# A change to a kernel

A Trainium2 kernel in raw Bass. Each change is traced through the code before it is run; then its result is given, and at the end why.

## The inputs

From the reference program:

~~~python
kernel_name = 'mk_gnn_resnorm_d1_gnn_r32_f2fc92'
~~~

The reference program's inputs, by name, type and shape:

~~~text
x: float32 [3125, 160]
src: int32 [103125]
dst: int32 [103125]
edge_attr_4: float32 [103125, 4]
edge_attr_64: float32 [103125, 64]
node_vec1: float32 [3125, 1]
L0_gnn_lin1_ws: float32 [64, 64]
L0_gnn_lin1_wv: float32 [32, 32]
L0_gnn_fc_w1: float32 [64, 64]
L0_gnn_fc_w2: float32 [64, 224]
L0_gnn_sc_ws: float32 [64, 96]
L0_gnn_sc_wv: float32 [32, 32]
L0_gnn_lin2_ws: float32 [96, 96]
L0_gnn_lin2_wv: float32 [128, 32]
~~~

## The kernel

This version passes the check below.

~~~python
import math
import numpy as np
import concourse.bass as bass
from concourse import mybir
from concourse.alu_op_type import AluOpType as ALU
F32 = mybir.dt.float32
I32 = mybir.dt.int32
ACT = mybir.ActivationFunctionType
AX = mybir.AxisListType
P = 128
S_CH, V_CH = 64, 32
FEAT = S_CH + 3 * V_CH
HID = 64
W_COLS = 2 * S_CH + 3 * V_CH
O_S = 96
O_ALL = O_S + 3 * V_CH
COMP = 4
WINDOW = 32
PROD = 2 * S_CH + 9 * V_CH
TILES = 7
UNIT = TILES * P
STEPS = [(0, 1), (2, 3), (4, 5), (6,)]
GROUPS = [(ab, ts) for ts in STEPS for ab in (0, 1)]
NG = len(GROUPS)
ORDER = [(ab, t) for ab, ts in GROUPS for t in ts]
SLOTS = len(ORDER)
FIRST = [sum(len(ts) for _, ts in GROUPS[:g]) for g in range(NG)]
HALF = FIRST[4]
HALF_COLS = 4 * P
C_W1 = 0
C_W2 = C_W1 + P
C_L1S = C_W2 + W_COLS
C_L1V = C_L1S + S_CH
C_SCS = C_L1V + 3 * V_CH
C_SCV = C_SCS + O_S
C_A = C_SCV + 3 * V_CH
C_V = C_A + P
C_C = C_V + 3 * O_ALL
W_PACK = C_C + V_CH
CROSS = [(0, 2, -1, 1), (1, 0, -1, 2), (1, 2, 1, 0), (2, 0, 1, 1), (0, 1, 1, 2), (2, 1, -1, 0)]
def build(nc, xs_d, xv_d, x_d, src_d, dst_tiles_d, dst_units_d, attr_d, edges_d, node_d, weights_d, out_d, n_nodes):
    node_tiles = math.ceil((n_nodes + 1) / P)
    NN = node_tiles * P
    n_units = dst_units_d.shape[0]
    pairs = n_units // 2
    last_base = NN - WINDOW
    last_rows = n_nodes - (node_tiles - 1) * P
    max_passes = math.ceil((n_nodes + 1) / WINDOW)
    assert n_nodes <= last_base and 0 < last_rows <= P
    sb = lambda name, shape, dt=F32: nc.alloc_sbuf_tensor(name, shape, dt)
    sem = nc.alloc_semaphore
    weights = sb("weights", [P, W_PACK])
    cross_neg = sb("cross_neg", [3 * V_CH, V_CH])
    node_attr = sb("node_attr", [P, node_tiles])
    attr = sb("attr", [P, pairs * SLOTS * COMP])
    rel = sb("rel", [P, pairs * SLOTS])
    dst_tiles = sb("dst_tiles", [P, pairs * SLOTS], I32)
    dst_units = sb("dst_units", [n_units, UNIT], I32)
    edges = sb("edges", [P, UNIT])
    index = [sb("index0", [P, HALF], I32), sb("index1", [P, SLOTS - HALF], I32)]
    ident = sb("ident", [P, P])
    ones = sb("ones", [P, P])
    iota = sb("iota", [P, WINDOW])
    window_step = sb("window_step", [P, 1])
    sums_a = sb("sums_a", [P, 3 * NN])
    sums_v = sb("sums_v", [3 * V_CH, 6 * NN])
    lo = sb("lo", [n_units, 1])
    hi = sb("hi", [n_units, 1])
    span = sb("span", [n_units, 1], I32)
    span_windows = sb("span_windows", [n_units, 1], I32)
    passes = sb("passes", [n_units, 1])
    diag = sb("diag", [n_units, 2 * n_units])
    unit_rows = sb("unit_rows", [P, 2 * n_units])
    pair_passes = sb("pair_passes", [P, pairs])
    total = sb("total", [P, 1])
    base_i = sb("base_i", [P, n_units], I32)
    passes_i = sb("passes_i", [P, pairs + 1], I32)
    ARENA = 2 * NN + node_tiles * FEAT
    arena = sb("arena", [P, ARENA])
    xs = arena[0:S_CH, 0:NN]
    xv = arena[0:3 * V_CH, NN:2 * NN]
    h_all = arena[:, 2 * NN:].rearrange("p (i c) -> p i c", c=FEAT)
    at = [0]
    def cut(n):
        at[0] += n
        assert at[0] <= ARENA
        return arena[:, at[0] - n:at[0]]
    products = cut(4 * 2 * PROD).rearrange("p (g t c) -> p g t c", g=4, t=2)
    selector = cut(SLOTS * P)
    gathered = cut(SLOTS * FEAT).rearrange("p (j c) -> p j c", c=FEAT)
    sums_sb = cut(2 * PROD).rearrange("p (u c) -> p u c", u=2)
    hidden = cut(UNIT)
    onehot = cut(HALF * WINDOW)
    y_all = h_all
    small = sb("small", [P, 2 * O_S + 2 * FEAT + 2 * 6])
    gate_sb = small[:, 0:2 * O_S].rearrange("p (s c) -> p s c", s=2)
    stage_y = small[:, 2 * O_S:2 * O_S + 2 * FEAT].rearrange("p (s c) -> p s c", s=2)
    bn = small[:, 2 * O_S + 2 * FEAT:].rearrange("p (s c) -> p s c", s=2)
    moments = sb("moments", [P, node_tiles * 2])
    rstd = sb("rstd", [P, node_tiles])
    banks = [nc.alloc_psum_tensor(f"bank{i}", [P, 512], F32) for i in range(8)]
    w_ps = banks[0:4]
    sums_ps = banks[4:6]
    turned_ps = banks[6]
    hidden_ps = banks[7]
    turned = turned_ps[:, :]
    table = nc.dram_tensor("h_table", [NN, FEAT], F32, kind="Internal").ap()
    s_weights = sem("weights_loaded")
    s_nodes = sem("node_attr_loaded")
    s_x = [sem(f"x_loaded{i}") for i in range(2)]
    s_dstu = sem("dst_units_loaded")
    s_dstt = sem("dst_tiles_loaded")
    s_attr = sem("attr_loaded")
    s_const = sem("constants_made")
    s_const_step = sem("constant_steps")
    s_lin1 = sem("lin1_scaled")
    s_out_w = sem("output_weights_scaled")
    s_h_mm = sem("h_multiplied")
    s_h_sb = sem("h_scaled")
    s_table = sem("table_stored")
    s_diag = sem("unit_diagonals_made")
    s_rows = sem("unit_rows_multiplied")
    s_ctl = sem("loop_counts_ready")
    s_chain = sem("vector_step_done")
    s_rel = sem("window_moved")
    s_edges = sem("edges_loaded")
    s_index = [sem("index0_loaded"), sem("index1_loaded")]
    s_gather = [sem(f"tile{j}_gathered") for j in range(SLOTS)]
    s_slot = sem("gather_slots_free")
    s_hid_mm = sem("hidden_multiplied")
    s_hid = sem("hidden_ready")
    s_w = sem("mlp_weights_ready")
    s_prod = sem("products_ready")
    s_onehot = sem("onehot_ready")
    s_sel = sem("selector_ready")
    s_agg = sem("group_summed")
    s_copied = [sem("sums_a_copied"), sem("sums_b_copied")]
    s_turned = sem("sums_transposed")
    s_added = sem("sums_added")
    s_zeroed = sem("accumulators_zeroed")
    s_xr = sem("x_rows_loaded")
    s_fin = sem("output_multiplied")
    s_gate = sem("gate_ready")
    s_yv = sem("residual_ready")
    s_mom = sem("moments_ready")
    s_std = sem("std_ready")
    s_norm = sem("rows_normalised")
    s_out = sem("output_stored")
    def w_of(rows, col, n):
        return weights[rows[0]:rows[1], col:col + n]
    def passes_of(eng, v):
        return eng.value_load(passes_i[0:1, bass.ds(v, 1)], min_val=1, max_val=max_passes)
    def counted(eng, reg):
        return eng.snap(reg, min_val=0, max_val=pairs * max_passes)
    X_SPLIT = (0, 13 * P, NN)
    with nc.Block() as block:
        @block.sync
        def _(sp):
            sp.dma_start(weights[:, :], weights_d).then_inc(s_weights, 16)
            sp.dma_start(dst_units[:, :], dst_units_d).then_inc(s_dstu, 16)
            for k in range(2):
                a, b = X_SPLIT[k:k + 2]
                sp.dma_start(xs[:, a:b], xs_d[:, a:b]).then_inc(s_x[k], 16)
                sp.dma_start(xv[:, a:b], xv_d[:, a:b]).then_inc(s_x[k], 16)
            sp.dma_start(attr[:, :], attr_d).then_inc(s_attr, 16)
            for a, b in ((0, 9), (9, 17), (17, node_tiles)):
                sp.wait_ge(s_h_sb, b)
                sp.dma_start(table[a * P:b * P, :].rearrange("(i p) c -> p i c", p=P),
                             h_all[:, a:b, :]).then_inc(s_table, 16)
            sp.wait_ge(s_ctl, 1)
            with sp.register("sync_iteration") as reg:
                sp.reg_mov(reg, 0)
                with sp.Fori(0, pairs) as v:
                    n = passes_of(sp, v)
                    with sp.Fori(0, n):
                        it = counted(sp, reg)
                        sp.wait_ge(s_hid_mm, it * 2)
                        sp.dma_start(edges[:, :], edges_d[bass.ds(v, 1), :, :].rearrange("a p n -> (a p) n"))\
                          .then_inc(s_edges, 16)
                        for half, (a, b) in enumerate(((0, HALF), (HALF, SLOTS))):
                            for j in range(a, b):
                                sp.wait_ge(s_gather[j], it * 16)
                            sp.dma_start(index[half][:, :],
                                         src_d[bass.ds(v, 1), :, a:b].rearrange("a p n -> (a p) n"))\
                              .then_inc(s_index[half], 16)
                        sp.reg_add(reg, reg, 1)
                it = counted(sp, reg)
                sp.wait_ge(s_hid_mm, it * 2)
                sp.dma_start(edges[:, :], edges_d[pairs - 1, :, :]).then_inc(s_edges, 16)
                sp.wait_ge(s_added, it * 2 + 2)
                sp.dma_start(xs, xs_d).then_inc(s_x[0], 16)
                sp.dma_start(xv, xv_d).then_inc(s_x[1], 16)
            full = node_tiles - 1
            sp.dma_start(y_all[:, 0:full, :], x_d[0:full * P, :].rearrange("(i p) c -> p i c", p=P))\
              .then_inc(s_xr, 16)
            sp.dma_start(y_all[0:last_rows, full, :], x_d[full * P:n_nodes, :]).then_inc(s_xr, 16)
            for a, b in ((0, 8), (8, 16), (16, full)):
                sp.wait_ge(s_norm, b)
                sp.dma_start(out_d[a * P:b * P, :].rearrange("(i p) c -> p i c", p=P), y_all[:, a:b, :])\
                  .then_inc(s_out, 16)
            sp.wait_ge(s_norm, node_tiles)
            sp.dma_start(out_d[full * P:n_nodes, :], y_all[0:last_rows, full, :]).then_inc(s_out, 16)
            sp.wait_ge(s_out, 4 * 16)
        @block.gpsimd
        def _(pool):
            pool.memset(ones[:, :], 1.0).then_inc(s_const, 1)
            pool.memset(ident[:, :], 0.0).then_inc(s_const_step, 1)
            pool.wait_ge(s_const_step, 1)
            pool.affine_select(out=ident[:, :], in_=ident[:, :], compare_op=ALU.not_equal, fill=1.0, base=0,
                               pattern=[[-1, P]], channel_multiplier=1).then_inc(s_const, 1)
            pool.iota(iota[:, :], pattern=[[1, WINDOW]], base=0, channel_multiplier=0,
                      allow_small_or_imprecise_dtypes=True).then_inc(s_const, 1)
            pool.memset(sums_v[:, :], 0.0).then_inc(s_zeroed, 1)
            pool.wait_ge(s_table, 3 * 16)
            pool.wait_ge(s_ctl, 1)
            with pool.register("pool_iteration") as reg:
                pool.reg_mov(reg, 0)
                with pool.Fori(0, pairs) as v:
                    n = passes_of(pool, v)
                    with pool.Fori(0, n):
                        it = counted(pool, reg)
                        for g, (ab, ts) in enumerate(GROUPS):
                            if g % 4 == 0:
                                pool.wait_ge(s_index[g // 4], it * 16 + 16)
                            pool.wait_ge(s_prod, it * NG + (g + 1))
                            pool.sem_inc(s_slot, 1)
                            for j in range(FIRST[g], FIRST[g] + len(ts)):
                                col = j - (g // 4) * HALF
                                pool.wait_ge(s_table, 3 * 16)
                                pool.indirect_dma_start(
                                    out=gathered[:, j, :], out_offset=None, in_=table,
                                    in_offset=bass.IndirectOffsetOnAxis(ap=index[g // 4][:, col:col + 1], axis=0))\
                                    .then_inc(s_gather[j], 16)
                        pool.reg_add(reg, reg, 1)
        @block.scalar
        def _(act):
            act.dma_start(node_attr[:, :], node_d).then_inc(s_nodes, 16)
            act.dma_start(dst_tiles[:, :], dst_tiles_d).then_inc(s_dstt, 16)
            act.wait_ge(s_nodes, 16)
            for i in range(node_tiles):
                act.wait_ge(s_h_mm, i + 1)
                nc.scalar.activation(h_all[:, i, :], w_ps[i % 4][:, 0:FEAT], ACT.Copy, scale=node_attr[:, i:i + 1])\
                  .then_inc(s_h_sb, 1)
            def silu(k, half, first):
                a, b = ((0, HALF_COLS), (HALF_COLS, UNIT))[half]
                act.wait_ge(s_hid_mm, k * 2 + (half + 1))
                if not first:
                    act.wait_ge(s_w, (k - 1) * NG + 4 * (half + 1))
                nc.scalar.activation(hidden[:, a:b], hidden_ps[:, 0:b - a], ACT.Silu, scale=1 / math.sqrt(HID))\
                  .then_inc(s_hid, 1)
            act.wait_ge(s_table, 3 * 16)
            silu(0, 0, True)
            silu(0, 1, True)
            act.wait_ge(s_ctl, 1)
            n_it = act.value_load(passes_i[0:1, pairs:pairs + 1], min_val=pairs, max_val=pairs * max_passes)
            with act.Fori(0, n_it) as it:
                silu(it + 1, 0, False)
                silu(it + 1, 1, False)
                for u in (0, 1):
                    act.wait_ge(s_agg, it * NG + (2 * NG - 1 + u))
                    act.wait_ge(s_turned, it * 2 + (u + 1))
                    nc.scalar.activation(sums_sb[:, u, :], sums_ps[u][:, 0:PROD], ACT.Copy)\
                      .then_inc(s_copied[u], 1)
            for i in range(node_tiles):
                rows = last_rows if i == node_tiles - 1 else P
                act.wait_ge(s_fin, i + 1)
                if i >= 2:
                    act.wait_ge(s_yv, i - 1)
                nc.scalar.activation(gate_sb[0:rows, i % 2, :], w_ps[i % 4][0:rows, 0:O_S], ACT.Sigmoid,
                                     scale=node_attr[0:rows, i:i + 1]).then_inc(s_gate, 1)
            act.wait_ge(s_mom, node_tiles + 1)
            nc.scalar.activation(rstd[:, :], rstd[:, :], ACT.Sqrt).then_inc(s_std, 1)
        @block.vector
        def _(dve):
            chain = [0]
            def link(ins):
                chain[0] += 1
                ins.then_inc(s_chain, 1)
                dve.wait_ge(s_chain, chain[0])
            def scale(rows, col, n, by):
                w = w_of(rows, col, n)
                return nc.vector.tensor_scalar(w, w, by, None, ALU.mult)
            dve.sem_inc(s_prod, NG)
            dve.wait_ge(s_weights, 16)
            scale((0, S_CH), C_L1S, S_CH, 1 / math.sqrt(S_CH))
            scale((0, 3 * V_CH), C_L1V, 3 * V_CH, 1 / math.sqrt(V_CH)).then_inc(s_lin1, 1)
            dve.wait_ge(s_dstu, 16)
            nc.vector.tensor_reduce(lo[:, :], dst_units[:, :], AX.X, ALU.min)
            link(nc.vector.tensor_reduce(hi[:, :], dst_units[:, :], AX.X, ALU.max))
            link(nc.vector.tensor_tensor(span[:, :], hi[:, :], lo[:, :], ALU.subtract))
            link(nc.vector.tensor_scalar(span_windows[:, :], span[:, :], int(math.log2(WINDOW)), None,
                                         ALU.logical_shift_right))
            link(nc.vector.tensor_scalar(passes[:, :], span_windows[:, :], 1.0, None, ALU.add))
            dve.wait_ge(s_const, 3)
            eye = ident[0:n_units, 0:n_units]
            nc.vector.tensor_scalar(diag[:, 0:n_units], eye, lo[:, 0:1], None, ALU.mult)
            nc.vector.tensor_scalar(diag[:, n_units:], eye, passes[:, 0:1], None, ALU.mult).then_inc(s_diag, 1)
            dve.wait_ge(s_rows, 1)
            link(nc.vector.tensor_copy(unit_rows[:, :], hidden_ps[:, 0:2 * n_units]))
            by_pair = unit_rows[:, n_units:].rearrange("p (v u) -> p v u", u=2)
            link(nc.vector.tensor_tensor(pair_passes[:, :], by_pair[:, :, 0], by_pair[:, :, 1], ALU.max))
            link(nc.vector.tensor_reduce(total[:, :], pair_passes[:, :], AX.X, ALU.add))
            nc.vector.tensor_copy(base_i[:, :], unit_rows[:, 0:n_units])
            nc.vector.tensor_copy(passes_i[:, 0:pairs], pair_passes[:, :])
            link(nc.vector.tensor_copy(passes_i[:, pairs:], total[:, :]))
            dve.sem_inc(s_ctl, 1)
            dve.wait_ge(s_dstt, 16)
            rel_v = rel[:, :].rearrange("p (v j) -> p v j", j=SLOTS)
            dst_v = dst_tiles[:, :].rearrange("p (v j) -> p v j", j=SLOTS)
            starts = unit_rows[:, 0:n_units].rearrange("p (v u) -> p v u", u=2)
            for u in (0, 1):
                quads = slice(0, 12)
                r = rel_v[:, :, quads].rearrange("p v (q u t) -> p v q u t", u=2, t=2)[:, :, :, u, :]
                d = dst_v[:, :, quads].rearrange("p v (q u t) -> p v q u t", u=2, t=2)[:, :, :, u, :]
                m = starts[:, :, u:u + 1].rearrange("p v (a b) -> p v a b", b=1).to_broadcast([P, pairs, 3, 2])
                nc.vector.tensor_tensor(r, d, m, ALU.subtract)
            link(nc.vector.tensor_tensor(rel_v[:, :, 12:14], dst_v[:, :, 12:14], starts, ALU.subtract))
            dve.sem_inc(s_rel, 1)
            c = 1 / math.sqrt(HID) / math.sqrt(16.0)
            scale((0, S_CH), C_SCS, O_S, 1 / math.sqrt(S_CH))
            scale((0, 3 * V_CH), C_SCV, 3 * V_CH, 1 / math.sqrt(V_CH))
            scale((0, S_CH), C_A, P, c / math.sqrt(96.0))
            scale((S_CH, P), C_A, P, c / math.sqrt(128.0))
            scale((0, V_CH), C_V, 3 * O_ALL, c / math.sqrt(128.0))
            scale((V_CH, 2 * V_CH), C_V, 3 * O_ALL, c / math.sqrt(96.0) / math.sqrt(3.0))
            rows = (2 * V_CH, 3 * V_CH)
            c3 = c / math.sqrt(128.0) / math.sqrt(2.0)
            for s in range(3):
                scale(rows, C_V + s * O_ALL, O_ALL, CROSS[s][2] * c3)
            nc.vector.tensor_scalar(cross_neg[:, :], w_of((0, 3 * V_CH), C_C, V_CH), -c3, None, ALU.mult)
            link(nc.vector.memset(window_step[:, :], float(WINDOW)))
            scale(rows, C_C, V_CH, c3).then_inc(s_out_w, 1)
            nc.vector.memset(sums_a[:, :], 0.0).then_inc(s_zeroed, 1)
            dve.wait_ge(s_table, 3 * 16)
            nc.vector.memset(sums_sb[:, 0, :], 0.0).then_inc(s_copied[0], 1)
            nc.vector.memset(sums_sb[:, 1, :], 0.0).then_inc(s_copied[1], 1)
            dve.wait_ge(s_attr, 16)
            dve.wait_ge(s_zeroed, 2)
            def multiply(it, g):
                ab, ts = GROUPS[g]
                n, j0 = len(ts), FIRST[g]
                w = w_ps[g % 4]
                dve.wait_ge(s_w, it * NG + (g + 1))
                dve.wait_ge(s_agg, it * NG + (g + 5))
                for k in range(n):
                    dve.wait_ge(s_gather[j0 + k], it * 16 + 16)
                wv = w[:, 0:n * W_COLS].rearrange("p (t c) -> p t c", t=n)
                es = gathered[:, j0:j0 + n, 0:S_CH].rearrange("p t (a c) -> p t a c", a=1)\
                    .to_broadcast([P, n, 2, S_CH])
                nc.vector.tensor_tensor(
                    products[:, g % 4, 0:n, 0:2 * S_CH].rearrange("p t (a c) -> p t a c", a=2),
                    wv[:, :, 0:2 * S_CH].rearrange("p t (a c) -> p t a c", a=2), es, ALU.mult)
                for k in range(n):
                    kinds = wv[:, k, 2 * S_CH:].rearrange("p (i a c) -> p i a c", i=1, a=3)\
                        .to_broadcast([P, 3, 3, V_CH])
                    ev = gathered[:, j0 + k, S_CH:].rearrange("p (i a c) -> p i a c", i=3, a=1)\
                        .to_broadcast([P, 3, 3, V_CH])
                    last = nc.vector.tensor_tensor(
                        products[:, g % 4, k, 2 * S_CH:].rearrange("p (i a c) -> p i a c", i=3, a=3),
                        kinds, ev, ALU.mult)
                last.then_inc(s_prod, 1)
            def select(it, v, half):
                a, b = ((0, HALF), (HALF, SLOTS))[half]
                n = b - a
                hot = onehot[:, 0:n * WINDOW].rearrange("p (j n) -> p j n", n=WINDOW)
                r = rel[:, bass.ds(v * SLOTS + a, n)].rearrange("p (j n) -> p j n", n=1).to_broadcast([P, n, WINDOW])
                io = iota[:, :].rearrange("p (j n) -> p j n", j=1).to_broadcast([P, n, WINDOW])
                dve.wait_ge(s_rel, it + 1)
                nc.vector.tensor_tensor(hot, io, r, ALU.is_equal).then_inc(s_onehot, 1)
                dve.wait_ge(s_onehot, it * 2 + (half + 1))
                dve.wait_ge(s_agg, it * NG + 4 * (half + 1))
                e = attr[:, bass.ds((v * SLOTS + a) * COMP, n * COMP)].rearrange("p (j k n) -> p j k n", k=COMP, n=1)\
                    .to_broadcast([P, n, COMP, WINDOW])
                nc.vector.tensor_tensor(
                    selector[:, a * P:b * P].rearrange("p (j k n) -> p j k n", k=COMP, n=WINDOW),
                    hot.rearrange("p j (k n) -> p j k n", k=1).to_broadcast([P, n, COMP, WINDOW]), e, ALU.mult)\
                    .then_inc(s_sel, 1)
            def add_sums(it, u, base):
                dve.wait_ge(s_turned, it * 2 + (u + 1))
                dve.wait_ge(s_added, it * 2 + u)
                def add(tensor, r0, r1, s0, n_sets, off, stride):
                    ps = bass.AP(turned_ps, r0 * 512 + off, [[512, r1 - r0], [stride, n_sets], [1, WINDOW]])
                    acc = tensor[r0:r1, s0 * NN:(s0 + n_sets) * NN].rearrange("p (s n) -> p s n", n=NN)\
                        [:, :, bass.ds(base, WINDOW)]
                    return nc.vector.tensor_tensor(acc, ps, acc, ALU.add)
                add(sums_a, 0, S_CH, 0, 1, 0, P)
                add(sums_a, S_CH, P, 0, 3, WINDOW, WINDOW)
                add(sums_v, 0, V_CH, 0, 3, P, P)
                add(sums_v, V_CH, 2 * V_CH, 0, 3, P + WINDOW, P + WINDOW)
                add(sums_v, 2 * V_CH, 3 * V_CH, 0, 4, P + 3 * WINDOW, 2 * WINDOW)
                add(sums_v, 2 * V_CH, 3 * V_CH, 4, 2, P + 2 * WINDOW, 2 * P).then_inc(s_added, 1)
            with dve.register("vector_iteration") as reg, dve.register("start_a") as reg_a, \
                    dve.register("start_b") as reg_b, dve.register("before_a") as old_a, \
                    dve.register("before_b") as old_b, dve.register("clamped") as tmp:
                dve.reg_mov(reg, 0)
                dve.reg_mov(old_a, 0)
                dve.reg_mov(old_b, 0)
                at_node = lambda r: dve.snap(r, min_val=0, max_val=last_base)
                with dve.Fori(0, pairs) as v:
                    n = passes_of(dve, v)
                    dve.reg_mov(reg_a, dve.value_load(base_i[0:1, bass.ds(v * 2, 1)], min_val=0, max_val=n_nodes))
                    dve.reg_mov(reg_b, dve.value_load(base_i[0:1, bass.ds(v * 2 + 1, 1)], min_val=0,
                                                      max_val=n_nodes))
                    with dve.Fori(0, n):
                        it = counted(dve, reg)
                        multiply(it, 0)
                        select(it, v, 0)
                        multiply(it, 1)
                        add_sums(it, 0, at_node(old_a))
                        multiply(it, 2)
                        multiply(it, 3)
                        select(it, v, 1)
                        r = rel[:, bass.ds(v * SLOTS, SLOTS)]
                        nc.vector.tensor_scalar(r, r, -float(WINDOW), None, ALU.add).then_inc(s_rel, 1)
                        multiply(it, 4)
                        add_sums(it, 1, at_node(old_b))
                        multiply(it, 5)
                        multiply(it, 6)
                        multiply(it, 7)
                        for start, old in ((reg_a, old_a), (reg_b, old_b)):
                            dve.reg_alu(old, start, last_base, ALU.min)
                            dve.reg_add(start, start, WINDOW)
                        dve.reg_add(reg, reg, 1)
                it = counted(dve, reg)
                add_sums(it, 0, at_node(old_a))
                add_sums(it, 1, at_node(old_b))
            dve.wait_ge(s_xr, 32)
            for i in range(node_tiles):
                rows = last_rows if i == node_tiles - 1 else P
                a = node_attr[0:rows, i:i + 1]
                o = w_ps[i % 4]
                gate = gate_sb[0:rows, i % 2, :]
                t = stage_y[0:rows, i % 2, :]
                dve.wait_ge(s_gate, i + 1)
                nc.vector.scalar_tensor_tensor(out=t[:, 0:S_CH], in0=o[0:rows, 0:S_CH], scalar=a,
                                               in1=gate[:, 0:S_CH], op0=ALU.mult, op1=ALU.mult)
                link(nc.vector.scalar_tensor_tensor(
                    out=t[:, S_CH:].rearrange("p (d k) -> p k d", k=3),
                    in0=o[0:rows, O_S:O_ALL].rearrange("p (k d) -> p k d", k=3), scalar=a,
                    in1=gate[:, S_CH:].rearrange("p (k d) -> p k d", k=1).to_broadcast([rows, 3, V_CH]),
                    op0=ALU.mult, op1=ALU.mult))
                y = y_all[0:rows, i, :]
                nc.vector.tensor_tensor(y, y, t, ALU.add).then_inc(s_yv, 1)
                dve.wait_ge(s_yv, i + 1)
                link(nc.vector.bn_stats(bn[0:rows, i % 2, :], y))
                nc.vector.bn_aggr(moments[0:rows, 2 * i:2 * i + 2], bn[0:rows, i % 2, :]).then_inc(s_mom, 1)
            dve.wait_ge(s_mom, node_tiles)
            full = node_tiles - 1
            variance = moments[:, :].rearrange("p (i m) -> p i m", m=2)[:, :, 1]
            link(nc.vector.memset(rstd[:, :], 1.0))
            nc.vector.tensor_scalar(rstd[:, 0:full], variance[:, 0:full], 1e-5, None, ALU.add)
            nc.vector.tensor_scalar(rstd[0:last_rows, full:], variance[0:last_rows, full:], 1e-5, None, ALU.add)\
              .then_inc(s_mom, 1)
            dve.wait_ge(s_std, 1)
            link(nc.vector.reciprocal(rstd[:, :], rstd[:, :]))
            for i in range(node_tiles):
                rows = last_rows if i == node_tiles - 1 else P
                y = y_all[0:rows, i, :]
                nc.vector.tensor_scalar(y, y, moments[0:rows, 2 * i:2 * i + 1], rstd[0:rows, i:i + 1],
                                        ALU.subtract, ALU.mult).then_inc(s_norm, 1)
        @block.tensor
        def _(pe):
            pe.sem_inc(s_agg, NG)
            pe.wait_ge(s_lin1, 1)
            for i in range(node_tiles):
                n0 = i * P
                if n0 in X_SPLIT:
                    pe.wait_ge(s_x[X_SPLIT.index(n0)], 32)
                if i >= 4:
                    pe.wait_ge(s_h_sb, i - 3)
                o = w_ps[i % 4]
                nc.tensor.matmul(o[:, 0:S_CH], xs[:, n0:n0 + P], w_of((0, S_CH), C_L1S, S_CH), start=True, stop=True)
                nc.tensor.matmul(o[:, S_CH:FEAT], xv[:, n0:n0 + P], w_of((0, 3 * V_CH), C_L1V, 3 * V_CH),
                                 start=True, stop=True).then_inc(s_h_mm, 1)
            pe.wait_ge(s_diag, 1)
            nc.tensor.matmul(hidden_ps[:, 0:2 * n_units], ones[0:n_units, :], diag[:, :], start=True, stop=True)\
              .then_inc(s_rows, 1)
            def hidden_half(k, half):
                a, b = ((0, HALF_COLS), (HALF_COLS, UNIT))[half]
                if half == 0:
                    pe.wait_ge(s_edges, k * 16 + 16)
                pe.wait_ge(s_hid, k * 2 + half)
                nc.tensor.matmul(hidden_ps[:, 0:b - a], w_of((0, P), C_W1, P), edges[:, a:b], start=True, stop=True)\
                  .then_inc(s_hid_mm, 1)
            def mlp(it, g):
                ab, ts = GROUPS[g]
                r0 = ab * HID
                pe.wait_ge(s_hid, it * 2 + (1 + g // 4))
                pe.wait_ge(s_prod, it * NG + (g + 5))
                for k, t in enumerate(ts):
                    last = nc.tensor.matmul(w_ps[g % 4][:, k * W_COLS:(k + 1) * W_COLS],
                                            hidden[r0:r0 + HID, t * P:(t + 1) * P],
                                            w_of((r0, r0 + HID), C_W2, W_COLS), start=True, stop=True)
                last.then_inc(s_w, 1)
            def sum_group(it, g):
                ab, ts = GROUPS[g]
                if g % 4 == 0:
                    pe.wait_ge(s_sel, it * 2 + (1 + g // 4))
                if g < 2:
                    pe.wait_ge(s_copied[ab], it + 1)
                pe.wait_ge(s_prod, it * NG + (NG + g + 1))
                for k, t in enumerate(ts):
                    j = FIRST[g] + k
                    last = nc.tensor.matmul(sums_ps[ab][:, 0:PROD], selector[:, j * P:(j + 1) * P],
                                            products[:, g % 4, k, :], start=(t == 0), stop=(t == TILES - 1))
                last.then_inc(s_agg, 1)
            def turn(it, u):
                pe.wait_ge(s_copied[u], it + 1)
                pe.wait_ge(s_added, it * 2 + u)
                nc.tensor.transpose(turned[:, 0:P], sums_sb[:, u, 0:2 * S_CH], ident[:, :])
                for i in range(3):
                    c0 = 2 * S_CH + i * 3 * V_CH
                    last = nc.tensor.transpose(turned[0:3 * V_CH, (i + 1) * P:(i + 2) * P],
                                               sums_sb[:, u, c0:c0 + 3 * V_CH], ident[:, :])
                last.then_inc(s_turned, 1)
            pe.wait_ge(s_ctl, 1)
            hidden_half(0, 0)
            hidden_half(0, 1)
            mlp(0, 0)
            mlp(0, 1)
            n_it = pe.value_load(passes_i[0:1, pairs:pairs + 1], min_val=pairs, max_val=pairs * max_passes)
            with pe.Fori(0, n_it) as it:
                mlp(it, 2)
                mlp(it, 3)
                sum_group(it, 0)
                sum_group(it, 1)
                turn(it, 0)
                mlp(it, 4)
                mlp(it, 5)
                sum_group(it, 2)
                sum_group(it, 3)
                turn(it, 1)
                mlp(it, 6)
                mlp(it, 7)
                hidden_half(it + 1, 0)
                sum_group(it, 4)
                hidden_half(it + 1, 1)
                sum_group(it, 5)
                mlp(it + 1, 0)
                mlp(it + 1, 1)
                sum_group(it, 6)
                sum_group(it, 7)
            turn(n_it, 0)
            turn(n_it, 1)
            pe.wait_ge(s_added, n_it * 2 + 2)
            pe.wait_ge(s_out_w, 1)
            pe.wait_ge(s_x[0], 48)
            pe.wait_ge(s_x[1], 48)
            for i in range(node_tiles):
                if i >= 4:
                    pe.wait_ge(s_yv, i - 3)
                o = w_ps[i % 4]
                n0 = i * P
                terms = [(xs[:, n0:n0 + P], w_of((0, S_CH), C_SCS, O_S), 0),
                         (xv[:, n0:n0 + P], w_of((0, 3 * V_CH), C_SCV, 3 * V_CH), O_S),
                         (sums_a[:, n0:n0 + P], w_of((0, P), C_A, P), 0)]
                for s in (1, 2):
                    terms.append((sums_a[:, s * NN + n0:s * NN + n0 + P], w_of((0, P), C_A + O_S, V_CH),
                                  O_S + s * V_CH))
                for s in range(3):
                    terms.append((sums_v[:, s * NN + n0:s * NN + n0 + P],
                                  w_of((0, 3 * V_CH), C_V + s * O_ALL, O_ALL), 0))
                for s in range(3, 6):
                    _, _, sign, k = CROSS[s]
                    terms.append((sums_v[:, s * NN + n0:s * NN + n0 + P],
                                  w_of((0, 3 * V_CH), C_C, V_CH) if sign > 0 else cross_neg[:, :], O_S + k * V_CH))
                for n, (lhs, rhs, col) in enumerate(terms):
                    last = nc.tensor.matmul(o[:, col:col + rhs.shape[1]], lhs, rhs, start=(n == 0),
                                            stop=(n == len(terms) - 1), skip_group_check=True)
                last.then_inc(s_fin, 1)
def kernel(x, src, dst, edge_attr_4, edge_attr_64, node_vec1, L0_gnn_lin1_ws, L0_gnn_lin1_wv, L0_gnn_fc_w1,
           L0_gnn_fc_w2, L0_gnn_sc_ws, L0_gnn_sc_wv, L0_gnn_lin2_ws, L0_gnn_lin2_wv):
    import concourse.bacc as bacc
    from concourse.bass_utils import run_bass_kernel_spmd
    arr = lambda a: np.ascontiguousarray(a)
    x, src, dst, e4, e64, a = map(arr, (x, src, dst, edge_attr_4, edge_attr_64, node_vec1))
    w1, w2 = arr(L0_gnn_fc_w1), arr(L0_gnn_fc_w2)
    l1s, l1v, scs, scv = map(arr, (L0_gnn_lin1_ws, L0_gnn_lin1_wv, L0_gnn_sc_ws, L0_gnn_sc_wv))
    l2s, l2v = map(arr, (L0_gnn_lin2_ws, L0_gnn_lin2_wv))
    n, e = x.shape[0], src.shape[0]
    tiles = math.ceil((n + 1) / P)
    NN = tiles * P
    pairs = math.ceil(e / (2 * UNIT))
    e_pad = pairs * 2 * UNIT
    def padded(v, fill=0):
        out = np.full((e_pad,) + v.shape[1:], fill, v.dtype)
        out[:e] = v
        return out
    def by_tile(v):
        v = v.reshape((pairs, 2, TILES, P) + v.shape[1:])
        v = np.stack([v[:, ab, t] for ab, t in ORDER], axis=1)
        return np.ascontiguousarray(np.swapaxes(v, 1, 2))
    src_t = by_tile(padded(src))
    dst_p = padded(dst, n)
    dst_t = np.ascontiguousarray(by_tile(dst_p).transpose(1, 0, 2)).reshape(P, pairs * SLOTS)
    attr_t = np.ascontiguousarray(by_tile(padded(e4)).transpose(1, 0, 2, 3)).reshape(P, pairs * SLOTS * COMP)
    edges = np.ascontiguousarray(padded(e64).reshape(pairs, 2, UNIT, HID).transpose(0, 1, 3, 2))\
        .reshape(pairs, 2 * HID, UNIT)
    xs = np.zeros((S_CH, NN), x.dtype)
    xs[:, :n] = x[:, :S_CH].T
    xv = np.zeros((3 * V_CH, NN), x.dtype)
    xv[:, :n] = x[:, S_CH:].reshape(n, V_CH, 3).transpose(2, 1, 0).reshape(3 * V_CH, n)
    node = np.zeros((NN,), a.dtype)
    node[:n] = a[:, 0]
    node = np.ascontiguousarray(node.reshape(tiles, P).T)
    w = np.zeros((P, W_PACK), w1.dtype)
    for u in (0, 1):
        w[u * HID:(u + 1) * HID, C_W1 + u * HID:C_W1 + (u + 1) * HID] = w1
        w[u * HID:(u + 1) * HID, C_W2:C_W2 + W_COLS] = w2
    w[:S_CH, C_L1S:C_L1S + S_CH] = l1s
    w[:S_CH, C_SCS:C_SCS + O_S] = scs
    w[:S_CH, C_A:C_A + O_S] = l2s[:S_CH]
    w[S_CH:, C_A + O_S:C_A + P] = l2v[:S_CH]
    for i in range(3):
        rows = slice(i * V_CH, (i + 1) * V_CH)
        w[rows, C_L1V + i * V_CH:C_L1V + (i + 1) * V_CH] = l1v
        w[rows, C_SCV + i * V_CH:C_SCV + (i + 1) * V_CH] = scv
        c = C_V + i * O_ALL
        w[0:V_CH, c + O_S + i * V_CH:c + O_S + (i + 1) * V_CH] = l2v[S_CH:S_CH + V_CH]
        w[V_CH:2 * V_CH, c:c + O_S] = l2s[S_CH:]
        k = CROSS[i][3]
        w[2 * V_CH:3 * V_CH, c + O_S + k * V_CH:c + O_S + (k + 1) * V_CH] = l2v[S_CH + V_CH:]
    w[2 * V_CH:3 * V_CH, C_C:] = l2v[S_CH + V_CH:]
    arrays = {"xs": xs, "xv": xv, "x": x, "src": src_t, "dst_tiles": dst_t,
              "dst_units": dst_p.reshape(pairs * 2, UNIT), "attr": attr_t, "edges": edges, "node": node, "weights": w}
    nc = bacc.Bacc("TRN2", target_bir_lowering=False, num_devices=1)
    args = [nc.dram_tensor(f"{k}_dram", v.shape, mybir.dt.from_np(v.dtype), kind="ExternalInput").ap()
            for k, v in arrays.items()]
    out = nc.dram_tensor("out_dram", x.shape, F32, kind="ExternalOutput").ap()
    build(nc, *args, out, n)
    r = run_bass_kernel_spmd(nc, [{f"{k}_dram": v for k, v in arrays.items()}], core_ids=[0])
    return r.results[0]["out_dram"]
~~~

## The check

Each version is built for the chip and then run in the instruction-level simulator with its race detector on. The run must end, and the outputs must be finite and agree with the reference within bounds. A version can fail by a data race, a semaphore race, a deadlock, NaN or inf, wrong values, a read of memory that it has not written, or a refusal by the build. The simulator fills memory that was never written with NaN and refuses most reads of bytes that still belong to an earlier tile.

## Change 1, to the kernel above

~~~diff
--- before.py
+++ after.py
@@ -125,6 +125,7 @@
     s_rel = sem("window_moved")
     s_edges = sem("edges_loaded")
     s_index = [sem("index0_loaded"), sem("index1_loaded")]
+    s_index_read = [sem("index0_read"), sem("index1_read")]
     s_gather = [sem(f"tile{j}_gathered") for j in range(SLOTS)]
     s_slot = sem("gather_slots_free")
     s_hid_mm = sem("hidden_multiplied")
@@ -174,20 +175,19 @@
                     n = passes_of(sp, v)
                     with sp.Fori(0, n):
                         it = counted(sp, reg)
-                        sp.wait_ge(s_hid_mm, it * 2)
+                        sp.wait_ge(s_hid_mm, it * 2 + 2)
                         sp.dma_start(edges[:, :], edges_d[bass.ds(v, 1), :, :].rearrange("a p n -> (a p) n"))\
                           .then_inc(s_edges, 16)
                         for half, (a, b) in enumerate(((0, HALF), (HALF, SLOTS))):
-                            for j in range(a, b):
-                                sp.wait_ge(s_gather[j], it * 16)
+                            sp.wait_ge(s_index_read[half], it + 1)
                             sp.dma_start(index[half][:, :],
                                          src_d[bass.ds(v, 1), :, a:b].rearrange("a p n -> (a p) n"))\
                               .then_inc(s_index[half], 16)
                         sp.reg_add(reg, reg, 1)
                 it = counted(sp, reg)
-                sp.wait_ge(s_hid_mm, it * 2)
+                sp.wait_ge(s_hid_mm, it * 2 + 2)
                 sp.dma_start(edges[:, :], edges_d[pairs - 1, :, :]).then_inc(s_edges, 16)
-                sp.wait_ge(s_added, it * 2 + 2)
+                sp.wait_ge(s_added, it * 2 + 4)
                 sp.dma_start(xs, xs_d).then_inc(s_x[0], 16)
                 sp.dma_start(xv, xv_d).then_inc(s_x[1], 16)
             full = node_tiles - 1
@@ -211,7 +211,8 @@
             pool.iota(iota[:, :], pattern=[[1, WINDOW]], base=0, channel_multiplier=0,
                       allow_small_or_imprecise_dtypes=True).then_inc(s_const, 1)
             pool.memset(sums_v[:, :], 0.0).then_inc(s_zeroed, 1)
-            pool.wait_ge(s_table, 3 * 16)
+            pool.sem_inc(s_index_read[0], 1)
+            pool.sem_inc(s_index_read[1], 1)
             pool.wait_ge(s_ctl, 1)
             with pool.register("pool_iteration") as reg:
                 pool.reg_mov(reg, 0)
@@ -229,7 +230,8 @@
                                 pool.wait_ge(s_table, 3 * 16)
                                 pool.indirect_dma_start(
                                     out=gathered[:, j, :], out_offset=None, in_=table,
-                                    in_offset=bass.IndirectOffsetOnAxis(ap=index[g // 4][:, col:col + 1], axis=0))\
+                                    in_offset=bass.IndirectOffsetOnAxis(ap=index[g // 4][:, col:col + 1], axis=0),
+                                    engine_sem=s_index_read[g // 4] if j in (HALF - 1, SLOTS - 1) else None)\
                                     .then_inc(s_gather[j], 16)
                         pool.reg_add(reg, reg, 1)
         @block.scalar
@@ -243,7 +245,7 @@
                   .then_inc(s_h_sb, 1)
             def silu(k, half, first):
                 a, b = ((0, HALF_COLS), (HALF_COLS, UNIT))[half]
-                act.wait_ge(s_hid_mm, k * 2 + (half + 1))
+                act.wait_ge(s_hid_mm, k * 2 + (half + 3))
                 if not first:
                     act.wait_ge(s_w, (k - 1) * NG + 4 * (half + 1))
                 nc.scalar.activation(hidden[:, a:b], hidden_ps[:, 0:b - a], ACT.Silu, scale=1 / math.sqrt(HID))\
@@ -281,6 +283,7 @@
                 w = w_of(rows, col, n)
                 return nc.vector.tensor_scalar(w, w, by, None, ALU.mult)
             dve.sem_inc(s_prod, NG)
+            dve.sem_inc(s_added, 2)
             dve.wait_ge(s_weights, 16)
             scale((0, S_CH), C_L1S, S_CH, 1 / math.sqrt(S_CH))
             scale((0, 3 * V_CH), C_L1V, 3 * V_CH, 1 / math.sqrt(V_CH)).then_inc(s_lin1, 1)
@@ -377,7 +380,7 @@
                     .then_inc(s_sel, 1)
             def add_sums(it, u, base):
                 dve.wait_ge(s_turned, it * 2 + (u + 1))
-                dve.wait_ge(s_added, it * 2 + u)
+                dve.wait_ge(s_added, it * 2 + (u + 2))
                 def add(tensor, r0, r1, s0, n_sets, off, stride):
                     ps = bass.AP(turned_ps, r0 * 512 + off, [[512, r1 - r0], [stride, n_sets], [1, WINDOW]])
                     acc = tensor[r0:r1, s0 * NN:(s0 + n_sets) * NN].rearrange("p (s n) -> p s n", n=NN)\
@@ -461,6 +464,7 @@
         @block.tensor
         def _(pe):
             pe.sem_inc(s_agg, NG)
+            pe.sem_inc(s_hid_mm, 2)
             pe.wait_ge(s_lin1, 1)
             for i in range(node_tiles):
                 n0 = i * P
@@ -475,11 +479,12 @@
             pe.wait_ge(s_diag, 1)
             nc.tensor.matmul(hidden_ps[:, 0:2 * n_units], ones[0:n_units, :], diag[:, :], start=True, stop=True)\
               .then_inc(s_rows, 1)
-            def hidden_half(k, half):
+            def hidden_half(k, half, first=False):
                 a, b = ((0, HALF_COLS), (HALF_COLS, UNIT))[half]
                 if half == 0:
                     pe.wait_ge(s_edges, k * 16 + 16)
-                pe.wait_ge(s_hid, k * 2 + half)
+                if half or not first:
+                    pe.wait_ge(s_hid, k * 2 + half)
                 nc.tensor.matmul(hidden_ps[:, 0:b - a], w_of((0, P), C_W1, P), edges[:, a:b], start=True, stop=True)\
                   .then_inc(s_hid_mm, 1)
             def mlp(it, g):
@@ -506,7 +511,7 @@
                 last.then_inc(s_agg, 1)
             def turn(it, u):
                 pe.wait_ge(s_copied[u], it + 1)
-                pe.wait_ge(s_added, it * 2 + u)
+                pe.wait_ge(s_added, it * 2 + (u + 2))
                 nc.tensor.transpose(turned[:, 0:P], sums_sb[:, u, 0:2 * S_CH], ident[:, :])
                 for i in range(3):
                     c0 = 2 * S_CH + i * 3 * V_CH
@@ -514,8 +519,8 @@
                                                sums_sb[:, u, c0:c0 + 3 * V_CH], ident[:, :])
                 last.then_inc(s_turned, 1)
             pe.wait_ge(s_ctl, 1)
-            hidden_half(0, 0)
-            hidden_half(0, 1)
+            hidden_half(0, 0, True)
+            hidden_half(0, 1, True)
             mlp(0, 0)
             mlp(0, 1)
             n_it = pe.value_load(passes_i[0:1, pairs:pairs + 1], min_val=pairs, max_val=pairs * max_passes)
@@ -542,7 +547,7 @@
                 sum_group(it, 7)
             turn(n_it, 0)
             turn(n_it, 1)
-            pe.wait_ge(s_added, n_it * 2 + 2)
+            pe.wait_ge(s_added, n_it * 2 + 4)
             pe.wait_ge(s_out_w, 1)
             pe.wait_ge(s_x[0], 48)
             pe.wait_ge(s_x[1], 48)
~~~

### Trace

1. The hunks in order:
 - `s_index_read` adds two semaphores.
 - SP: the `s_hid_mm` waits rise by 2, the `s_gather[j]` waits before reloading `index[half]` become one `s_index_read[half]` wait, and the last `s_added` wait rises by 2.
 - Pool: one `s_table` wait before the loop goes, and two `sem_inc` are added.
 - Pool: `engine_sem` is attached to the gathers j = HALF-1 and SLOTS-1.
 - ACT: the `silu` wait is `half + 3`.
 - DVE: `sem_inc(s_added, 2)`, and the `add_sums` wait rises by 2.
 - PE: `sem_inc(s_hid_mm, 2)`; the first `hidden_half` skips its zero-valued `s_hid` wait; both `turn` and the tail wait on `s_added` rise by 2.

2. Constants. `GROUPS` has sizes 2,2,2,2,2,2,1,1, so `FIRST` = 0,2,4,6,8,10,12,13, HALF = 8, SLOTS = 14. Gathers j = 0..7 use `index[0]`, 8..13 use `index[1]`. The tagged gathers are j = 7 (g = 3, index 0) and j = 13 (g = 7, index 1). Each is the last user of its buffer, and `s_index_read[g // 4]` names the right semaphore.

3. `s_index_read` by hand. Pool's `sem_inc` gives 1. SP at it = 0 waits for 1 and loads. Pool waits `s_index[0]` >= 16, issues j = 0..7, and the tagged one makes it 2. SP at it = 1 waits for 2. A middle trip it = 5 waits for 6 = 1 + 5 tagged gathers. The last trip n-1 waits for n, and 1 + (n-1) is there. One increment stays unused, harmlessly. Can the first wait be met by a tagged gather instead of the `sem_inc`? No: that gather needs the index load which follows the wait.

4. Does the last gather's engine signal cover the reads of columns 0..6? On SWDGE the Q7 cores compute the descriptors, and the index columns are needed then. The Trainium skill's GPSIMD page says each core takes instructions in turn, and an instruction completes only when all eight cores have signalled. Completion of j = 7's engine part thus implies every core is past j = 0..6. The warning about consecutive Pool instructions concerns a reader running ahead without a wait; here SP waits on the completion. The data DMAs may still be in flight, but they carry addresses already built. Whether `engine_sem` fires at that completion, and by 1, is builder behaviour not printed; its name and use agree with it. This is the main residual doubt.

5. What else did the removed `s_gather` waits order? Two increments of `s_gather[j]` could overlap if the next gather were issued early. Pool at trip it+1, group g waits `s_prod` >= (it+1)*8 + g+1. With the initial 8, that means `multiply(it, g)` has completed, and it waited `s_gather[j0 + k]` >= it*16+16. For it = 0, g = 0: the gather of trip 1 needs 9, the first product; that product needed 16. So only one gather per semaphore is in flight, and the write to `gathered[:, j, :]` is behind its reader.

6. Can two loads share `s_index[half]`? The load of trip it+1 needs the tagged gather of trip it, issued after Pool passed `s_index` >= it*16+16. Ordered. SP can now run ahead of completed gathers, but not past these points.

7. Arena reuse at the end: SP's xs/xv and `y_all` loads overwrite products and gathered. Do they still follow all gathers? SP waits `s_added` >= 2n+4; the final adds follow on DVE every `multiply`, each of which waited for its gathers. Closed without the SP waits on gathers.

8. The removed Pool `s_table` wait. What could start early is a gather reading `table` or writing the arena while `h_all` is stored. Each gather still has `pool.wait_ge(s_table, 3 * 16)` directly before it. Before it stand the two added `sem_inc` on `s_index_read`, `value_load` of `passes_i`, after `s_ctl`, and `sem_inc(s_slot, 1)`, which nobody waits on; none of them touches `table` or the arena. Closed.

9. `s_hid_mm`. PE adds 2 first, then one per half. Trip 0: SP waits 2, loads edges; PE waits `s_edges` 16, matmul makes 3; `silu(0,0)` waits 3, then `s_hid` = 1 releases half 1, making 4, and `silu(0,1)` waits 4. Trip it = 1: SP waits 4, meaning both halves of k = 0 have read `edges`. After the loop SP waits 2n+2: halves of k = n-1 done; the last edges load gives (n+1)*16, matching `hidden_half(n, 0)`. Can a matmul increment stand in for the initial 2? No matmul can run until SP has passed the wait for 2. All users of the semaphore (two in SP, one in `silu`) moved.

10. The first `hidden_half(0, 0, True)` drops a wait for 0. `hidden_ps` was last read by DVE's `unit_rows` copy, which is linked before `s_ctl`, and PE waits `s_ctl`. With half = 1 the wait `s_hid` >= 1 remains, so half 1 does not overwrite the bank under Silu.

11. `s_added`. DVE adds 2 early. `turn(0,0)` waits 2, `add_sums(0,0)` waits 2 and gives 3; `turn(0,1)` waits 3, `add_sums(0,1)` gives 4. Trip 5: `turn(5,0)` waits 12 = 2+10. After n trips the value is 2n+2; `turn(n,0)` waits 2n+2, the add gives 2n+3, `turn(n,1)` waits 2n+3, the last gives 2n+4. SP and PE wait for exactly 2n+4. An early DVE increment cannot replace an add, since both come from one engine with the constant first and each add waits for its predecessor. No waiter was left at the old constant.

12. Deadlock search: SP trip it+1 waits for gather 7 of trip it, then gather 13 of trip it for half 1. Gather 13 of trip it needs `multiply(it-1, 7)`, which needs `s_w` and `s_agg` from loads of trip it-1 and the edges of trip it, all issued earlier. The edges load for it+1 waits on `hidden_half(it,1)`, issued in PE's trip it-1. It stands before the index loads as before. No cycle appears. Semaphore count is below the 256 on the core, of which some are reserved.

13. Weighing. Every offset agrees in first, middle and last trips, and the removed waits are covered by `s_prod` and the per-gather `s_table` wait. The riskiest new access is the reload of `index[half]` while the gathers' data is still moving, closed by `sp.wait_ge(s_index_read[half], it + 1)` with the tagged last gather. If `engine_sem` meant something else, a race on the index would be the fault. The forecast is a pass.

Verdict before the run: it passes the check (chance of passing: 83 in 100).

### Result

The version failed with a data race.

~~~text
RaceCondition: Single-core race (core 0)
WRITE(index0) without proper synchronization with prior op READ(index0) that updates tile0_gathered to 16, but this WRITE only waited on tile0_gathered >= 0. The current op is SDMA packets on HWDGE queue of SP (qSPDynamicHW) engines 0,1,2,3,4,5,6,7,8,9,10,11,12,13,14,15 (#14 on engine 0).
Prior Instruction I-198 :  PL DMACopy out=[dt.float32@arena_set+5120:[[10400, 128], [1, 160]]] in=[dt.float32@h_table_set:[[160, 3200], [1, 160]], dt.int32@index0_set:[[8, 128], [1, 1]], R[Pool_last_index_196]] queue=qPoolDynamic mode=Copy oob_is_err=True cce_op=AluOpType.bypass single_packet=False ant_dge_precooked=False  update:S[tile0_gathered]+=16
Current Instruction I-109 :  SP DMACopy out=[dt.int32@index0_set:[[8, 128], [1, 8]], R64[SP_bcreg0_lo:SP_bcreg0_hi]] in=[dt.int32@src_dram_set:R[SP_tmp_107][[14, 128], [1, 8]], R64[SP_bcreg0_lo:SP_bcreg0_hi]] queue=qSPDynamicHW mode=Copy oob_is_err=True cce_op=AluOpType.bypass single_packet=False ant_dge_precooked=True  update:S[index0_loaded]+=16
~~~

## Why change 1 failed

Another version passed the same check. Against the failing version:

~~~diff
--- before.py
+++ after.py
@@ -25,6 +25,7 @@
 ORDER = [(ab, t) for ab, ts in GROUPS for t in ts]
 SLOTS = len(ORDER)
 FIRST = [sum(len(ts) for _, ts in GROUPS[:g]) for g in range(NG)]
+INDEX_COLS = [(FIRST[2 * q], FIRST[2 * q + 1] + len(STEPS[q])) for q in range(len(STEPS))]
 HALF = FIRST[4]
 HALF_COLS = 4 * P
 C_W1 = 0
@@ -57,7 +58,7 @@
     dst_tiles = sb("dst_tiles", [P, pairs * SLOTS], I32)
     dst_units = sb("dst_units", [n_units, UNIT], I32)
     edges = sb("edges", [P, UNIT])
-    index = [sb("index0", [P, HALF], I32), sb("index1", [P, SLOTS - HALF], I32)]
+    index = [sb(f"index{q}", [P, b - a], I32) for q, (a, b) in enumerate(INDEX_COLS)]
     ident = sb("ident", [P, P])
     ones = sb("ones", [P, P])
     iota = sb("iota", [P, WINDOW])
@@ -124,8 +125,7 @@
     s_chain = sem("vector_step_done")
     s_rel = sem("window_moved")
     s_edges = sem("edges_loaded")
-    s_index = [sem("index0_loaded"), sem("index1_loaded")]
-    s_index_read = [sem("index0_read"), sem("index1_read")]
+    s_index = [sem(f"index{q}_loaded") for q in range(len(INDEX_COLS))]
     s_gather = [sem(f"tile{j}_gathered") for j in range(SLOTS)]
     s_slot = sem("gather_slots_free")
     s_hid_mm = sem("hidden_multiplied")
@@ -178,11 +178,11 @@
                         sp.wait_ge(s_hid_mm, it * 2 + 2)
                         sp.dma_start(edges[:, :], edges_d[bass.ds(v, 1), :, :].rearrange("a p n -> (a p) n"))\
                           .then_inc(s_edges, 16)
-                        for half, (a, b) in enumerate(((0, HALF), (HALF, SLOTS))):
-                            sp.wait_ge(s_index_read[half], it + 1)
-                            sp.dma_start(index[half][:, :],
+                        for q, (a, b) in enumerate(INDEX_COLS):
+                            sp.wait_ge(s_prod, it * NG + 2 * (q + 1))
+                            sp.dma_start(index[q][:, :],
                                          src_d[bass.ds(v, 1), :, a:b].rearrange("a p n -> (a p) n"))\
-                              .then_inc(s_index[half], 16)
+                              .then_inc(s_index[q], 16)
                         sp.reg_add(reg, reg, 1)
                 it = counted(sp, reg)
                 sp.wait_ge(s_hid_mm, it * 2 + 2)
@@ -211,8 +211,6 @@
             pool.iota(iota[:, :], pattern=[[1, WINDOW]], base=0, channel_multiplier=0,
                       allow_small_or_imprecise_dtypes=True).then_inc(s_const, 1)
             pool.memset(sums_v[:, :], 0.0).then_inc(s_zeroed, 1)
-            pool.sem_inc(s_index_read[0], 1)
-            pool.sem_inc(s_index_read[1], 1)
             pool.wait_ge(s_ctl, 1)
             with pool.register("pool_iteration") as reg:
                 pool.reg_mov(reg, 0)
@@ -221,17 +219,16 @@
                     with pool.Fori(0, n):
                         it = counted(pool, reg)
                         for g, (ab, ts) in enumerate(GROUPS):
-                            if g % 4 == 0:
-                                pool.wait_ge(s_index[g // 4], it * 16 + 16)
+                            if g % 2 == 0:
+                                pool.wait_ge(s_index[g // 2], it * 16 + 16)
                             pool.wait_ge(s_prod, it * NG + (g + 1))
                             pool.sem_inc(s_slot, 1)
                             for j in range(FIRST[g], FIRST[g] + len(ts)):
-                                col = j - (g // 4) * HALF
+                                col = j - INDEX_COLS[g // 2][0]
                                 pool.wait_ge(s_table, 3 * 16)
                                 pool.indirect_dma_start(
                                     out=gathered[:, j, :], out_offset=None, in_=table,
-                                    in_offset=bass.IndirectOffsetOnAxis(ap=index[g // 4][:, col:col + 1], axis=0),
-                                    engine_sem=s_index_read[g // 4] if j in (HALF - 1, SLOTS - 1) else None)\
+                                    in_offset=bass.IndirectOffsetOnAxis(ap=index[g // 2][:, col:col + 1], axis=0))\
                                     .then_inc(s_gather[j], 16)
                         pool.reg_add(reg, reg, 1)
         @block.scalar
~~~

SP reloads `index[half]` while the checker still counts the previous trip's gathers as reading it. The message pairs I-109, the write of `index0`, with I-198, the gather that updates `tile0_gathered`. The change removed `for j in range(a, b): sp.wait_ge(s_gather[j], it * 16)`. At it = 1 that wait demanded 16 from each of gathers 0 to 7. The only remaining order is `sp.wait_ge(s_index_read[half], it + 1)`, whose value 2 comes from `engine_sem` on gather 7. That signal does not count as completion of gather 0, so the message sees `tile0_gathered >= 0`.

The deciding rule comes from the message, and agrees with the DMA page's advice to order by the full completion semaphore. The message does not say why `engine_sem` on gather 7 does not cover gather 0's read.

The repair waits `s_prod >= it * NG + 2 * (q + 1)`. At it = 1, q = 0 this is 10, reached by `multiply(0, 1)`, after waits for 16 on gathers 0 to 3, exactly the columns of the new `index[0]`. This is real ordering, not silencing.

Harm on a chip is unclear (not run): the Trainium skill has Q7 cores building SWDGE descriptors.

The trace in hindsight. Step 4 went wrong: "Completion of j = 7's engine part thus implies every core is past j = 0..6." It carried the eight-core completion account of Pool compute instructions over to indirect DMAs, whose descriptors the skill assigns to a pair of Q7 cores. It also took the meaning of `engine_sem` from its name. The printed code showed the gap: gathers 0 to 6 and 8 to 12 get `None`, and each gather's own completion is `.then_inc(s_gather[j], 16)`, which SP no longer awaited.

Step 6 holds for `s_index` increments but gives no completed read. Step 12 overstated one dependency: `multiply(it-1, 7)` needs `mlp(it-1, 7)` and `sum_group(it-1, 3)`, both before `hidden_half(it, 0)`, so it does not need the edges of trip it. No cycle follows from either reading. Step 13 named the right access and fallback fault, then closed it with the very wait in doubt. The recounts in steps 5, 9 and 11 hold.

To carry over. When a reload of an indirect DMA's index buffer stops waiting on the gathers' completion semaphores, find for every gather that reads the buffer a wait that follows its own full increment, directly or, for instance, through a consumer. An early signal on the last gather is not such a wait.
